# A change to a kernel

A Trainium2 kernel in Tile. Each change is traced through the code before it is run; then its result is given, and at the end why.

## The inputs

The reference program's inputs, by name, type and shape:

~~~text
x: float32 [4, 512, 512]
ctx_2048: float32 [4, 1024, 512]
mask_BxS2_bk0: bool [4, 1024]
g_xattn: float32 [2]
g_ffn: float32 [2]
L0_ffn_router_w: float32 [8, 512]
L0_ffn_wg: float32 [8, 512, 512]
L0_ffn_wu: float32 [8, 512, 512]
L0_ffn_wd: float32 [8, 512, 512]
L1_xattn_Wq: float32 [512, 512]
L1_xattn_bq: float32 [512]
L1_xattn_Wk: float32 [512, 512]
L1_xattn_bk: float32 [512]
L1_xattn_Wv: float32 [512, 512]
L1_xattn_bv: float32 [512]
L1_xattn_Wo: float32 [512, 512]
L1_xattn_bo: float32 [512]
L1_ffn_w1: float32 [8, 512, 2048]
L1_ffn_b1: float32 [8, 2048]
L1_ffn_w2: float32 [8, 2048, 512]
L1_ffn_b2: float32 [8, 512]
~~~

## The kernel

This version passes the check below. Parts that the changes do not touch are left out, as marked.

~~~python
from contextlib import ExitStack
import concourse.bass as bass
import concourse.tile as tile
from concourse import mybir
from concourse.masks import make_identity
from concourse._compat import with_exitstack
FP = mybir.dt.float32
BF = mybir.dt.bfloat16
F8 = mybir.dt.float8e4
U8 = mybir.dt.uint8
U32 = mybir.dt.uint32
AF = mybir.ActivationFunctionType
ALU = mybir.AluOpType
AX = mybir.AxisListType
PSUM = bass.MemoryType.PSUM
P = 128
# ... lines 17 to 47 left out
):
    nc = tc.nc
    B, S, D = x.shape
    M = mem.shape[1]
    E = wgT.shape[0]
    F = w1.shape[2]
    NT = S // P
    NK = D // P
    NM = M // P
    NF = F // P
    NH = 16
    HD = D // NH
    CAP = S // E
    HALF = 512
    def pool(stack, name, bufs=1, side=None, space=None):
        kw = {"name": name, "bufs": bufs}
        if side is not None:
            kw["side"] = side
        if space is not None:
            kw["space"] = space
        return stack.enter_context(tc.tile_pool(**kw))
# ... lines 69 to 72 left out
    ident_bf = const.tile([P, P], BF, tag="ident_bf", name="ident_bf")
# ... lines 74 to 79 left out
    for e in range(E):
        nc.gpsimd.memset(iota_e[:, e : e + 1], float(e))
    xs = []
    for b in range(B):
# ... lines 84 to 107 left out
    def ln_part(b, j, tag):
        if j == 0:
            mv_of[b] = stat.tile([P, NT, 2], FP, tag="mv", name=f"mv_{tag}_{b}", bufs=6)
        bn = stat.tile([P, 6], FP, tag="bn", name=f"bn_{tag}_{b}_{j}")
# ... lines 112 to 136 left out
    def ln_stats(b, tag, eng):
        mv = mv_of.pop(b)
        return mv[:, :, 0], rsqrt(mv[:, :, 1], NT, f"{tag}_{b}", eng)
# ... lines 140 to 149 left out
    NQ = B * NT
# ... lines 151 to 160 left out
    oh_all = sortp.tile([P, NQ, E], BF, tag="oh_all", name="oh_all")
# ... lines 162 to 166 left out
    earlier = sortp.tile([P, P], BF, tag="earlier", name="earlier")
# ... lines 168 to 172 left out
    ones_b = sortp.tile([P, P], BF, tag="ones_b", name="ones_b")
    nc.gpsimd.memset(ones_b, 1.0)
    room_e = sortp.tile([P, E], FP, tag="room_e", name="room_e")
    for e in range(E):
        nc.gpsimd.memset(room_e[:, e : e + 1], float(e * ROOM))
# ... lines 178 to 199 left out
    def place_of(n):
        return (n // NT + 1) % B, n % NT
    back_of = {}
    def fetch_row(back, b, j):
        t = ((b - 1) % B) * NT + j
# ... lines 205 to 209 left out
    def add_row(b, j, eng):
        xt = xs[b][:, j, :]
        eng.tensor_tensor(xt, xt, back_of.pop((b, j)), ALU.add)
# ... lines 213 to 221 left out
    memc = pool(late_stack, "memc")
# ... lines 223 to 226 left out
    def ln_tile(n, tag):
        b, j = place_of(n)
        bn = sst.tile([P, 6], FP, tag="bn", name=f"bn_{tag}_{n}")
        nc.vector.bn_stats(bn, xs[b][:, j, :])
        mv = sst.tile([P, 2], FP, tag="mv1", name=f"mv_{tag}_{n}")
        nc.vector.bn_aggr(mv, bn)
        ve = sst.tile([P, 1], FP, tag="ve1", name=f"ve_{tag}_{n}")
        nc.vector.tensor_scalar(ve, mv[:, 1:2], LN_EPS, None, ALU.add)
        lv = sst.tile([P, 1], FP, tag="lv1", name=f"lv_{tag}_{n}")
        nc.scalar.activation(lv, mv[:, 1:2], AF.Ln, bias=eps_t)
        r0 = sst.tile([P, 1], FP, tag="r01", name=f"r0_{tag}_{n}")
        nc.scalar.activation(r0, lv, AF.Exp, scale=-0.5)
        q0 = sst.tile([P, 1], FP, tag="q01", name=f"q0_{tag}_{n}")
        nc.vector.tensor_scalar(q0, r0, r0, ve, ALU.mult, ALU.mult)
        q1 = sst.tile([P, 1], FP, tag="q11", name=f"q1_{tag}_{n}")
        nc.vector.tensor_scalar(q1, q0, -0.5, 1.5, ALU.mult, ALU.add)
        rstd = sst.tile([P, 1], FP, tag=f"rs1{tag}", name=f"rstd_{tag}_{n}", bufs=4)
        nc.vector.tensor_scalar(rstd, q1, r0, None, ALU.mult)
        return mv, rstd
    def normalise_tile(dst, n, mv, rstd):
        b, j = place_of(n)
# ... lines 248 to 250 left out
    with ExitStack() as st:
        rawp = pool(st, "raw")
        wk = pool(st, "a_work", bufs=2)
        ps_s = pool(st, "a_ps_s", bufs=1, space=PSUM)
        ps_p = pool(st, "a_ps_p", bufs=2, space=PSUM)
        ps_1 = pool(st, "a_ps_1", bufs=1, space=PSUM)
        st.enter_context(
            tc.manual_schedule(engines={ET.PE, ET.Activation, ET.DVE, ET.Pool, ET.SP})
        )
        scale0 = 1.0 / float(D) ** 0.5
        mem_of, raw_of, asum_of, xn_of, xnT_of, pr_of, prT_of, s_of = (
# ... lines 262 to 265 left out
        def load_x(p):
            b = place_of(p * NT)[0]
            nc.sync.dma_start(out=xs[b], in_=x[b].rearrange("(t p) d -> p t d", p=P))
        def load_memT(p):
            b = place_of(p * NT)[0]
# ... lines 271 to 277 left out
        def load_first():
            b = place_of(0)[0]
# ... lines 280 to 284 left out
            t = memp.tile([P, NK, M], FP, tag="memT", name=f"memT_{b}", bufs=1)
            m = memp.tile([P, NM, D], FP, tag="mem", name=f"mem_{b}")
            nc.sync.dma_start(out=xs[b][:, 0, :], in_=x_0[:, 0, :])
            for h in range(M // HALF):
                for k in range(0, NK, 2):
                    nc.sync.dma_start(
                        out=t[:, k : k + 2, bass.ts(h, HALF)],
                        in_=memT_0[:, k : k + 2, bass.ts(h, HALF)],
# ... lines 293 to 300 left out
        def load_mem(p):
            b = place_of(p * NT)[0]
# ... lines 303 to 315 left out
        def set_valid(p):
# ... lines 317 to 320 left out
            else:
                junk = rawp.tile([P, NK * D], BF, tag="junk", name=f"junk_mk_{p}", bufs=1)
# ... lines 323 to 339 left out
        def weight_sum(q):
            asum = sst.tile([P, 1], FP, tag="asum", name=f"asum_{q}")
            junk = rawp.tile([P, NK * D], BF, tag="junk", name=f"junk_{q}", bufs=1)
            nc.scalar.activation(junk, raw_of[q], AF.Abs, accum_out=asum)
            asum_of[q] = asum
        def weight_scale(q):
            e, k = divmod(q, 3)
            tot = ps_1.tile([P, 512], FP, tag="tot", name=f"tot_{q}")
            nc.tensor.matmul(
                tot[:, 0:1], lhsT=ones, rhs=asum_of.pop(q), start=True, stop=True
# ... lines 350 to 359 left out
        def weight_store(q):
            e, k = divmod(q, 3)
            t = rawp.tile([P, NK * D], F8, tag="tern", name=f"t_{q}", bufs=3)
            nc.scalar.activation(t, raw_of.pop(q), AF.Copy, bias=-MAGIC, saturate=False)
# ... lines 364 to 371 left out
        def turn_x(n):
            xn = xn_of.pop(n)
            tp = ps_1.tile([P, NK, P], FP, tag="tpx", name=f"a_tp_{n}")
            for k in range(NK):
                nc.tensor.transpose(tp[:, k, :], xn[:, bass.ts(k, P)], ident)
            xnT = wk.tile([P, NK, P], FP, tag="xnT", name=f"a_xnT_{n}")
            nc.scalar.copy(xnT, tp)
            xnT_of[n] = xnT
        def scores(n):
            xnT, memT_t = xnT_of.pop(n), mem_of[n // NT][0]
            s_ps = ps_s.tile([P, M], FP, tag="s", name=f"a_s_{n}")
            for h in range(M // HALF):
                for k in range(NK):
                    nc.tensor.matmul(
                        s_ps[:, bass.ts(h, HALF)], lhsT=xnT[:, k, :],
                        rhs=memT_t[:, k, bass.ts(h, HALF)],
                        start=(k == 0), stop=(k == NK - 1),
                    )
            s_of[n] = s_ps
        def softmax(n):
# ... lines 392 to 394 left out
            nc.vector.tensor_tensor_reduce(
                out=pr, in0=s_of.pop(n), in1=bias, scale=scale0, scalar=-3.0e38,
# ... lines 397 to 403 left out
        def turn_p(n):
            pr = pr_of[n][0]
            prT = wk.tile([P, NM, P], FP, tag="prT", name=f"a_prT_{n}")
            for h in range(NM // 4):
                tp = ps_p.tile([P, 4, P], FP, tag="tp", name=f"a_tp2_{n}_{h}")
                for c in range(4):
                    nc.tensor.transpose(tp[:, c, :], pr[:, bass.ts(h * 4 + c, P)], ident)
                nc.scalar.copy(prT[:, bass.ts(h, 4), :], tp)
            prT_of[n] = prT
        def readout(n, between=None):
            prT, mem_t = prT_of.pop(n), mem_of[n // NT][1]
            o_ps = ps_1.tile([P, D], FP, tag="o", name=f"a_o_{n}")
            for c in range(NM):
# ... lines 417 to 420 left out
                if between is not None:
                    between(c)
            return o_ps
        def finish(n, o_ps):
            b, j = place_of(n)
            rr = sst.tile([P, 1], FP, tag="rr", name=f"a_rr_{n}")
            nc.vector.reciprocal(rr, pr_of.pop(n)[1])
# ... lines 428 to 432 left out
        def early_keys(ps, h, ks=range(NK)):
            for k in ks:
                nc.tensor.matmul(
                    ps[:, bass.ts(h, HALF)], lhsT=proj["k"][:, k, 0:P],
                    rhs=mem_of[B - 1][0][:, k, bass.ts(h, HALF)],
# ... lines 438 to 447 left out
        def route_2(n):
            xn, am = route_of[n]
            tp = ps_1.tile([P, NK, P], FP, tag="tpx", name=f"b_tp_{n}")
            for k in range(NK):
                nc.tensor.transpose(tp[:, k, :], xn[:, bass.ts(k, P)], ident)
            xnT = wk.tile([P, NK, P], FP, tag="bxnT", name=f"b_xnT_{n}", bufs=1)
            nc.scalar.copy(xnT, tp)
# ... lines 455 to 462 left out
            nc.vector.tensor_scalar(
                row[:, 0 : 2 * D].bitcast(BF), xn, -MAGIC, 127.0, ALU.add, ALU.min
# ... lines 465 to 488 left out
        def route_4(n):
# ... lines 490 to 504 left out
            else:
                total = sst.tile([P, E], BF, tag="oh_sum", name=f"b_ohsum_{n}")
# ... lines 507 to 520 left out
            row = route_of.pop(n)[1]
# ... lines 522 to 537 left out
        def warm(n, count):
            tot = ps_1.tile([P, 512], FP, tag="tot", name=f"tot_pe_{n}")
            for i in range(count):
                nc.tensor.matmul(
                    tot, lhsT=idle[:, 0:P], rhs=idle, start=(i == 0), stop=(i == count - 1)
                )
        idle = rawp.tile([P, 512], BF, tag="idle", name="idle_pe", bufs=1)
# ... lines 545 to 607 left out
        k0_ps = ps_s.tile([P, M], FP, tag="s", name="c_k_0")
# ... lines 609 to 616 left out
        v_all = memp.tile([P, NM, D], FP, tag="memT", name="c_v", bufs=1)
        acc_all = memp.tile([P, 4, 2, S], FP, tag="mem", name="c_acc")
        nc.scalar.activation(kT_all[:, 0, :], k0_ps, AF.Identity, bias=bk_t[:, 0:1])
    wk_t, wv_t, wq_t, wo_t = (proj[k] for k in "kvqo")
    memT_of = {0: mem_of[B - 1][0]}
    with ExitStack() as st:
        wk = pool(st, "b_work", bufs=2)
        wt_p = pool(st, "b_wt", bufs=3)
        ps_1 = pool(st, "b_ps_1", bufs=1, space=PSUM)
        ps_g = pool(st, "b_ps_g", bufs=2, space=PSUM)
        st.enter_context(
            tc.manual_schedule(engines={ET.PE, ET.Activation, ET.DVE, ET.Pool, ET.SP})
        )
        def small(shape, tag, dt=FP):
            return sortp.tile(shape, dt, tag=tag, name=f"b_{tag}")
        def per_tile(v):
            return v.unsqueeze(1).to_broadcast([P, NS, v.shape[-1]])
        def keys_0(o, n, ps, ks=range(NK)):
            for k in ks:
                nc.tensor.matmul(
                    ps, lhsT=wk_t[:, k, bass.ts(o, P)],
                    rhs=memT_of[0][:, k, bass.ts(n, HALF)],
                    start=(k == 0), stop=(k == NK - 1),
                )
            if k == NK - 1:
                nc.scalar.activation(
                    kT_all[:, o, bass.ts(n, HALF)], ps, AF.Identity, bias=bk_t[:, o : o + 1]
                )
        def values_0(c, ps, ks=range(NK)):
# ... lines 646 to 716 left out
        nc.vector.tensor_scalar(widx, expert, float(P), lane, ALU.mult, ALU.add)
# ... lines 718 to 738 left out
        def turn(src, tag, i, copy):
            tp = ps_1.tile([P, NK, P], BF, tag=f"t{tag[0]}", name=f"b_tp_{tag}_{i}")
            for k in range(NK):
                nc.tensor.transpose(tp[:, k, :], src[:, bass.ts(k, P)], ident_bf)
            dst = wk.tile([P, NK, P], BF, tag=tag, name=f"b_{tag}_{i}")
            copy(dst, tp)
            return dst
        def up(i):
            xT, w = xT_of.pop(i), wt_of[i]
            gu = []
            for m in range(2):
                ps = ps_g.tile([P, D], FP, tag=f"g{m}", name=f"b_g{m}_{i}")
# ... lines 751 to 768 left out
        def gate(i):
            r = h_of[i]
            h = wk.tile([P, D], FP, tag="h", name=f"b_h_{i}", bufs=3)
            nc.vector.tensor_tensor(h, gu_of.pop(i)[1], r, ALU.mult)
            hm = sst.tile([P, 1], FP, tag="hm", name=f"b_hm_{i}")
            nc.vector.tensor_reduce(hm, h, AX.X, ALU.max, apply_absolute_value=True)
            c1 = c_of.pop(i)
# ... lines 776 to 787 left out
        def whole_2(i):
            h, _ = h_of.pop(i)
            hi = wk.tile([P, D], BF, tag="hi", name=f"b_hi_{i}", bufs=3)
            nc.vector.tensor_scalar(hi, h, -MAGIC, 127.0, ALU.add, ALU.min)
            hi_of[i] = hi
        def down(i, hT, tag="y"):
# ... lines 794 to 796 left out
            w = wt_of.pop(i)
# ... lines 798 to 803 left out
        def store_y(i):
            y = wk.tile([P, D], FP, tag="y", name=f"b_ys_{i}", bufs=3)
            nc.scalar.activation(y, y_of.pop(i), AF.Copy, scale=cg_of.pop(i))
# ... lines 807 to 819 left out
            nc.vector.tensor_tensor(picked, ohs, per_tile(wsc[:, k]), ALU.mult)
            nc.vector.tensor_reduce(ws_all[:, k, :], picked, AX.X, ALU.add)
        mine = small([P, NQ, E], "mine")
        nc.vector.tensor_tensor(
            mine, oh_all, off.unsqueeze(1).to_broadcast([P, NQ, E]), ALU.mult
        )
        posf = small([P, NQ], "posf")
        nc.vector.tensor_reduce(posf, mine, AX.X, ALU.add)
        nc.vector.tensor_tensor(pos, posf, rank_all, ALU.add)
        terms_at = [0, 1, 2] + [i for i in range(4, NS) if i % 3]
        for i in range(-1, NS):
            if 3 <= i + 3 < NS:
                fetch(i + 3)
                fetch_w(i + 3)
            hT = None
            if 0 <= i - 3 < NS:
                hT = turn(hi_of.pop(i - 3), "hT", i - 3, nc.vector.tensor_copy)
            if 0 <= i - 4 < NS:
                store_y(i - 4)
            if 0 <= i - 2 < NS:
                whole_1(i - 2)
                whole_2(i - 2)
            if 0 <= i < NS:
                up(i)
                scales(i)
                square(i)
            if i + 1 < NS:
                row = row_of[i + 1][:, 0 : 2 * D].bitcast(BF)
                xT_of[i + 1] = turn(row, "xT", i + 1, nc.scalar.copy)
                if i == -1:
                    keys_0(1, 1, k_1b, range(2, NK))
            if i in terms_at:
                some_terms(terms_at.index(i))
            if hT is not None:
                down(i - 3, hT)
            if 0 <= i < NS:
                gate(i)
        i = NS - 1
        whole_1(i - 1)
        hT = turn(hi_of.pop(i - 2), "hT", i - 2, nc.scalar.copy)
        store_y(i - 3)
        k_2a = bank("g0", "k_2a")
        keys_0(2, 0, k_2a, range(0, 1))
        down(i - 2, hT)
        keys_0(2, 0, k_2a, range(1, 2))
        whole_1(i)
        whole_2(i - 1)
        whole_2(i)
        store_y(i - 2)
        hT = [
            turn(hi_of.pop(i - 1), "hT", i - 1, nc.vector.tensor_copy),
            turn(hi_of.pop(i), "xT", i, nc.vector.tensor_copy),
        ]
        down(i - 1, hT[0], "g1")
        down(i, hT[1], "g0")
        store_y(i - 1)
        store_y(i)
        keys_0(2, 0, k_2a, range(2, NK))
        keys_0(2, 1, bank("g1", "k_2b"))
        for j in range(NT):
            fetch_row(acc_all[:, j, 1, :], 0, j)
        def normal_0(j):
            mv, r0 = row_stats.pop(j)
            rstd = newton(mv[:, 1:2], r0, 1, f"c_{j}", nc.vector)
            nmr = stat.tile([P, 1], FP, tag="nmr1", name=f"nmr_r_{j}")
            nc.vector.tensor_scalar(nmr, mv[:, 0:1], rstd, -1.0, ALU.mult, ALU.mult)
            nc.scalar.activation(
                acc_all[:, j, 0, :], xs[0][:, j, :], AF.Identity, bias=nmr, scale=rstd
            )
        row_0(0)
        values_0(1, bank("y", "vp_1"))
        row_0(1)
        normal_0(0)
        values_0(2, bank("g0", "vp_2"))
        row_0(2)
        normal_0(1)
        row_0(3)
        normal_0(2)
        normal_0(3)
    sort_stack.close()
# ... lines 900 to 914 stand in the diff
        ET = mybir.EngineType
        st.enter_context(
            tc.manual_schedule(engines={ET.PE, ET.Activation, ET.DVE, ET.Pool})
        )
        NG = B * NK
        U = 16
        AHEAD = 21
        LAG = 4
        T0 = NG * U - AHEAD + 1
        R0 = T0 - 15
        ones_bf = big.tile([P, P], BF, tag="ones_bf", name="c_ones_bf")
        nc.gpsimd.memset(ones_bf, 1.0)
        pieces = []
        for i in range(2):
            t = big.tile([P, NT, 4, HD], BF, tag=f"pc{i}", name=f"c_pc_{i}")
            nc.gpsimd.memset(t, 0.0)
            pieces.append(t)
        kT_of = {g: kT_all[:, g % NK, :] for g in range(NG)}
        qT_of, oT_of = {}, {}
        mxn_of, mT_of, e_of, acc_of, ou_of, rec_of = {}, {}, {}, {}, {}, {}
        rstd_of, xn_of, xnT_of = {}, {}, {}
        o_bank = ps_o.tile([P, S], FP, tag="o", name="c_o")
        def load_memory(b):
            t = memc.tile([P, NK, M], FP, tag="memT", name=f"c_memT_{b}", bufs=1)
            nc.sync.dma_start(out=t, in_=memT[b].rearrange("(k p) m -> p k m", p=P))
            memT_of[b] = t
        def normal_act(tag, b, j):
            xn = wk.tile([P, D], FP, tag="xn", name=f"{tag}_xn_{b}_{j}")
            rstd, nmr = rstd_of[tag, b]
            nc.scalar.activation(
                xn, xs[b][:, j, :], AF.Identity, bias=nmr[:, j : j + 1],
                scale=rstd[:, j : j + 1],
            )
            return xn
        def row_scales(tag, b):
            mean, rstd = ln_stats(b, tag, nc.gpsimd)
            nmr = stat.tile([P, NT], FP, tag=f"nmr{tag}", name=f"nmr_{tag}_{b}", bufs=B - 1)
            nc.gpsimd.tensor_tensor(nmr, mean, rstd, ALU.mult)
            nc.gpsimd.tensor_scalar(nmr, nmr, -1.0, None, ALU.mult)
            rstd_of[tag, b] = rstd, nmr
        def normalise_q(b, j):
            if j == 0:
                xnT_of[b] = [
                    big.tile([P, 2, S], FP, tag="e", name=f"c_xnT_{b}_{i}", bufs=EB)
                    for i in range(2)
                ]
# ... lines 961 to 967 stand in the diff
                evacuate(i // by_act, xnT_of[b][i][:, :, bass.ts(j, P)], tp[:, 2 * i : 2 * i + 2, :])
# ... lines 969 to 975 stand in the diff
                        start=(k == 0), stop=(k == NK - 1),
                    )
                qT = big.tile([P, S], FP, tag="qT", name=f"c_qT_{b}_{o}", bufs=6)
                nc.vector.tensor_scalar(
                    qT, ps, bq_t[:, o : o + 1], scale1, ALU.add, ALU.mult
                )
                qT_of[b * NK + o] = qT
        open_of = {}
        def part(h):
            return range(NK) if h is None else range(2 * h, 2 * h + 2)
# ... lines 986 to 992 stand in the diff
                    ps, lhsT=wk_t[:, k, bass.ts(o, P)],
                    rhs=memT_of[b][:, k, bass.ts(n, HALF)],
                    start=(k == 0), stop=(k == NK - 1),
                )
            if h == 0:
                return
            del open_of["k", g, n]
            nc.scalar.activation(
                kT_of[g][:, bass.ts(n, HALF)], ps, AF.Identity, bias=bk_t[:, o : o + 1]
            )
# ... lines 1003 to 1009 stand in the diff
                nc.tensor.matmul(
                    ps, lhsT=memT_of[b][:, k, bass.ts(c, P)], rhs=wv_t[:, k, :],
                    start=(k == 0), stop=(k == NK - 1),
                )
            if h == 0:
                return
            del open_of["v", b, c]
# ... lines 1017 to 1023 stand in the diff
                        start=(o == 0), stop=(o == NK - 1),
                    )
                y = wk.tile([P, D], FP, tag="xn", name=f"c_y_{b}_{j}")
# ... lines 1027 to 1032 stand in the diff
            if t >= 0 and t < NG * U:
                g, k = divmod(t, U)
                c, p = divmod(k, 2)
                todo_t = (2 * p, 2 * p + 1) if t < T0 else range(4)
            u = t + AHEAD
            if u < NG * U:
                gs, ks = divmod(u, U)
                jn, ph = divmod(ks, 2)
                j, n = divmod(jn, 2)
                if ks == 0:
                    mxn_of[gs] = stat.tile(
# ... lines 1044 to 1063 stand in the diff
                    s_of[i], lhsT=qT_of[gs][r, bass.ts(j, P)],
                    rhs=kT_of[gs][r, bass.ts(n, HALF)], start=True, stop=True,
                )
            for i in todo_t:
                r = slice(i * HD, (i + 1) * HD)
                nc.tensor.matmul(
# ... lines 1070 to 1075 stand in the diff
                        [P, 2, S], FP, tag="e", name=f"c_e_{t + m // 2}", bufs=EB
                    )
                nc.scalar.activation(e_t[:, i % 2, :], t_of[i], AF.Exp)
            for i in todo_s:
                nc.vector.tensor_reduce(
                    mxn_of[gs][:, j, i, n : n + 1], s_of[i], AX.X, ALU.max
                )
        def split_maxima(g):
            mxn, pc = mxn_of.pop(g), pieces[g % 2]
            mm = stat.tile([P, NT, 4], FP, tag="cmm", name=f"c_mm_{g}")
            nc.vector.tensor_reduce(mm, mxn, AX.X, ALU.max)
            nm = stat.tile([P, NT, 4], FP, tag="cnm", name=f"c_nm_{g}")
            nc.gpsimd.tensor_scalar(nm, mm, -1.0, None, ALU.mult)
            for i in range(3):
                nc.gpsimd.tensor_copy(pc[:, :, :, i], nm)
# ... lines 1091 to 1097 stand in the diff
                )
            mT = wk.tile([P, S], BF, tag="mT", name=f"c_mT_{g}")
            nc.scalar.copy(mT, tp.rearrange("p j q -> p (j q)"))
            mT_of[g] = mT
        def weigh(g, c, h):
            b, o = divmod(g, NK)
            hs = bass.ts(h, S // 2)
            for i in range(4):
                nc.tensor.matmul(
                    o_bank[i * HD : (i + 1) * HD, hs],
                    lhsT=v_all[:, c, bass.ts(o * 4 + i, HD)],
                    rhs=e_of[g * U + 2 * c + i // 2][:, i % 2, hs],
                    start=(c == 0 and h == 0), stop=(c == NM - 1 and h == 1),
                )
            if c == NM - 1 and h == 1:
                ou_of[g] = wk.tile([P, S], FP, tag="ou", name=f"c_ou_{g}", bufs=1)
                nc.scalar.copy(ou_of[g], o_bank)
        one_chain = [g for g in range(2, NG - 2) if g not in (3, 7, 11)]
        chains = []
        def add_chunks(t):
            g, k = divmod(t, U)
            c, p = divmod(k, 2)
            if c == 0 or (g == NG - 1 and c >= NM - 2):
                return
            if c == 4 and (g not in one_chain or p == 0):
                return
            eng = nc.vector if t >= T0 else nc.gpsimd
            h = 1 if g in one_chain else c // 4
            if c == 1 or c == 5 and g not in one_chain:
                turn = chains.count(p) % 2
                chains.append(p)
                acc = acc_all[:, 2 * turn + p]
                acc_of[g, h, p] = acc
                eng.tensor_tensor(acc, e_of[t - 2], e_of[t], ALU.add)
            else:
# ... lines 1133 to 1139 stand in the diff
                    (e_of[g * U + 2 * c], e_of[g * U + 2 * c + 1]) for c in (NM - 2, NM - 1)
                ]
            for n, term in enumerate(terms):
                for i in range(4):
                    nc.tensor.matmul(
                        ps[i * HD : (i + 1) * HD, :], lhsT=ones[:, 0:HD],
                        rhs=term[i // 2][:, i % 2, :],
                        start=(n == 0), stop=(n == len(terms) - 1),
                    )
            if h == 1 and g == NG - 1:
                return ps
            if h == 0 or g in one_chain:
                rec_of[g] = wk.tile([P, S], FP, tag="rec", name=f"c_rec_{g}", bufs=1)
                nc.scalar.copy(rec_of[g], ps)
            else:
                nc.vector.tensor_tensor(rec_of[g], rec_of[g], ps, ALU.add)
        def divide(g, q):
            rq = rec_of[g][:, bass.ts(q, P)]
            nc.vector.reciprocal(rq, rq)
            if q == NT - 1:
                oT = big.tile([P, S], FP, tag="oT", name=f"c_oT_{g}", bufs=5)
                eng = nc.vector if g == NG - 2 else nc.gpsimd
                eng.tensor_tensor(oT, ou_of.pop(g), rec_of[g], ALU.mult)
                oT_of[g] = oT
        out_of, tp_of = {}, {}
        def reuse_memory():
            t = memc.tile([P, 2, NK, D], FP, tag="memT", name="c_wo_d_w", bufs=1)
            nc.sync.dma_start(out=t[:, 0], in_=WoT.rearrange("(k p) o -> p k o", p=P))
            nc.sync.dma_start(
                out=t[:, 1], in_=w1[0, :, 0:D].rearrange("(k p) f -> p k f", p=P)
            )
            xt = w3p.tile([P, NK, B, S], FP, tag="w3", name="d_xnT")
            return t[:, 0], t[:, 1], xt
        def normal_d(b, j, mean, rstd):
            xn = wk.tile([P, D], FP, tag="xn", name=f"d_xn_{b}_{j}")
            nc.vector.tensor_scalar(
                xn, xs[b][:, j, :], mean, rstd, ALU.subtract, ALU.mult
# ... lines 1177 to 1183 stand in the diff
                return tp
            leave_d(tp, b, j, eng)
        def leave_d(tp, b, j, eng):
            dst = d_xnT[:, :, b, bass.ts(j, P)]
            if eng is nc.scalar:
                nc.scalar.copy(dst, tp)
            else:
                nc.vector.tensor_copy(dst, tp)
        def ln_last(j):
            bn = stat.tile([P, 6], FP, tag="bn", name=f"bn_e_{j}")
            nc.vector.bn_stats(bn, xs[B - 1][:, j, :])
            mv = stat.tile([P, 2], FP, tag="mv1", name=f"mv_e_{j}", bufs=4)
# ... lines 1196 to 1202 stand in the diff
                    start=(o == 0), stop=False,
                )
            out_of[j] = ps
        def out_end(j):
            nc.tensor.matmul(
                out_of[j], lhsT=oT_of[NG - 1][:, bass.ts(j, P)], rhs=wo_last[:, NK - 1, :],
                start=False, stop=True,
            )
            xt = xs[B - 1][:, j, :]
            nc.vector.scalar_tensor_tensor(
                xt, out_of.pop(j), gate_x1, xt, ALU.mult, ALU.add
            )
        def divide_last(j, ps):
            q = bass.ts(j, P)
            g = NG - 1
            if j == 0:
                oT_of[g] = big.tile([P, S], FP, tag="oT", name=f"c_oT_{g}", bufs=5)
            rq = rec_of[g][:, q]
            nc.vector.tensor_tensor(rq, rq, ps[:, q], ALU.add)
            nc.vector.reciprocal(rq, rq)
            nc.vector.tensor_tensor(oT_of[g][:, q], ou_of[g][:, q], rq, ALU.mult)
        LEAD = AHEAD + 2
        early = {}
        for i, (f, args) in enumerate(
            [(project_v, (0, c)) for c in (6, 7)] + [(project_k, (3, n)) for n in range(2)]
        ):
            for h in range(2):
                if (i, h) != (0, 0):
                    early[4 * i + 2 * h - AHEAD + 1] = (f, args, h)
        stats_at = {89: ("c", 2), 121: ("d", 0), 153: ("c", 3), 185: ("d", 1), 217: ("d", 2)}
        xnT_of[0] = [
            big.tile([P, 2, S], FP, tag="e", name=f"c_xnT_0_{i}", bufs=EB) for i in range(2)
        ]
        for j in range(NT):
            xn_of[0, j] = acc_all[:, j, 0, :]
            turn_q(0, j, 2 if j < NT - 1 else 1)
# ... lines 1239 to 1244 stand in the diff
                    b = d // (NK * U)
                    normalise_q(b, j)
                d = t + LEAD + NT - j
                if d % (NK * U) == 0 and 1 <= d // (NK * U) < B:
                    turn_q(d // (NK * U), j)
            if (t + LEAD) % U == 0 and 0 <= t + LEAD < NG * U:
                g = (t + LEAD) // U
                if g >= NK:
                    for q in range(NT):
                        divide((t - 24) // U, q)
                    if t // U in one_chain:
                        acc = acc_of[t // U, 1, 0]
                        nc.vector.tensor_tensor(acc, acc, e_of[t - 1], ALU.add)
                if t in stats_at:
                    tag, b = stats_at[t]
                    for j in range(NT):
                        ln_part(b, j, tag)
                if g % NK == 0:
                    project_q(g // NK)
                if g >= NK:
                    project_k(g, 0)
                    project_k(g, 1)
            d = t - R0
            if 2 <= d < 14:
                leave_d(
                    tp_of.pop(d - 2), *divmod(d - 2, NT), (nc.vector, nc.scalar)[d % 2]
                )
            if 0 <= d < 12:
                b, j = divmod(d, NT)
                xn_of[b, j] = normal_act("d", b, j)
            if t >= -AHEAD and (t < T0 or t % 2 == 0):
                score_pairs(t)
            if t - 1 in stats_at:
                tag, b = stats_at[t - 1]
                row_scales(tag, b)
            if t in early:
                f, args, h = early[t]
                f(*args, h)
            for b, w, d in [(1, 4, t + LEAD)] + [(b, 8, t + 84 - b * NK * U) for b in (2, 3)]:
                if 0 <= d < 4 * w and d % w == 0:
                    back = (
                        acc_all[:, d // w, 0, :] if b == 1 else
                        wk.tile([P, D], FP, tag="xn", name=f"b_back_{b}_{d}")
                    )
                    fetch_row(back, b, d // w)
                if 0 <= d < 4 * w and d % w == w // 2 + 1:
                    add_row(b, d // w, nc.gpsimd)
                if b == 1 and w < d < 5 * w and d % w == 1:
                    ln_part(b, d // w - 1, "c")
                if b == 1 and d == 4 * w + 3:
                    row_scales("c", b)
            if (t + 6) % U == 0 and 0 <= (t + 6) // U < NG:
                split_maxima((t + 6) // U)
            if 0 <= t < NG * U:
                add_chunks(t)
            if (t + 2) % U == 0 and 0 <= (t + 2) // U < NG:
                turn_maxima((t + 2) // U)
            if 0 <= t - LAG < NG * U:
                g, k = divmod(t - LAG, U)
                if k == 0 and g % NK == 0 and g:
                    for c in range(NM):
                        project_v(g // NK, c)
                if t < T0:
                    weigh(g, k // 2, k % 2)
                elif t % 2 == 0:
                    weigh(g, k // 2, 0)
                    weigh(g, k // 2, 1)
            d = t - R0 - 1
            if 0 <= d < 12:
                b, j = divmod(d, NT)
                tp_of[d] = turn_d(ps_s, "s", b, j, xn_of.pop((b, j)), None)
            d = t - 2 * LAG
            if 0 <= d < NG * U - 1 and (d % U == 15 or d % U == 7 and d // U not in one_chain):
                sum_chunks(d // U, d % U // 8)
            if (t + LEAD) % (NK * U) == (NK - 1) * U and 0 <= t:
                b = (t + LEAD) // (NK * U) + 1
                if b < B:
                    load_memory(b)
            d = t - 24
            if d >= 0 and d % U < NT and d // U in (0, NG - 3, NG - 2):
                divide(d // U, d % U)
            d = t - 29
            if 0 <= d < (NG - 1) * U and d % (NK * U) == (NK - 1) * U:
                project_out(d // (NK * U))
            if t == NG * U - 38:
                wo_last, w1_first, d_xnT = reuse_memory()
            if t == NG * U - 49:
                nc.vector.tensor_scalar(bo_t, bo_t, gate_x1, None, ALU.mult)
            d = t - (NG * U - 48)
            if 0 <= d < 4 * NT and d % 4 == 0:
                xt = xs[B - 1][:, d // 4, :]
                nc.gpsimd.tensor_tensor(xt, xt, bo_t, ALU.add)
        out_begin(0)
        ps = sum_chunks(NG - 1, 1)
# ... lines 1339 to 1342 left out
        xn = normal_d(B - 1, 0, *ln_last(0))
# ... lines 1344 to 1348 left out
        turn_d(ps_s, "s", B - 1, 0, xn, nc.scalar)
# ... lines 1350 to 1352 left out
    with ExitStack() as st:
        wp = pool(st, "d_w", bufs=8)
        wk = pool(st, "d_work", bufs=2)
        ps_t = pool(st, "d_ps_t", bufs=2, space=PSUM)
        ps_h = pool(st, "d_ps_h", bufs=3, space=PSUM)
        ps_o = pool(st, "d_ps_o", bufs=2, space=PSUM)
# ... lines 1359 to 1361 left out
        for j in range(1, NT):
            xn = normal_d(B - 1, j, *ln_last(j))
            turn_d(ps_t, "tp", B - 1, j, xn, (nc.vector, nc.scalar)[j % 2])
        for e in range(E):
            w1c, w2c = [], []
            for n in range(NW):
# ... lines 1368 to 1370 left out
                t = wp.tile([P, NK, FW], FP, tag="w", name=f"d_w1_{e}_{n}")
# ... lines 1372 to 1375 left out
            for n in range(NW):
                t = wp.tile([P, NF // NW, D], FP, tag="w", name=f"d_w2_{e}_{n}")
# ... lines 1378 to 1383 left out
            hT = wk.tile([P, NF, B * CAP], FP, tag="hT", name=f"d_hT_{e}")
            for f in range(NF):
                ps = ps_h.tile([P, 512], FP, tag="h", name=f"d_h_{e}_{f}")
                n, fo = divmod(f, NF // NW)
                for k in range(NK):
                    nc.tensor.matmul(
                        ps[:, 0 : B * CAP],
# ... lines 1391 to 1394 left out
                nc.scalar.activation(
                    hT[:, f, :], ps[:, 0 : B * CAP], AF.Gelu, bias=b1_t[:, e, f : f + 1]
# ... lines 1397 to 1399 left out
            rows = slice(r0, r0 + CAP)
            for half in range(B * CAP // P):
                last = e == E - 1 and half == B * CAP // P - 1
                for o in ((slice(0, D // 2), slice(D // 2, D)) if last else (slice(0, D),)):
                    ps = ps_o.tile([P, D], FP, tag="o", name=f"d_o_{e}_{half}_{o.start}")
# ... lines 1405 to 1412 left out
                    elif half == 0:
                        nc.vector.tensor_scalar(b2_t, b2_t, gate_f1, None, ALU.mult)
                        for b in range(B):
# ... lines 1416 to 1428 left out
def kernel(**inputs):
# ... lines 1430 to 1432 left out
    a = {k: np.asarray(v) for k, v in inputs.items()}
    E, _, F = a["L1_ffn_w1"].shape
# ... lines 1435 to 1458 left out
    arrays = {f"in_{k}": np.ascontiguousarray(v) for k, v in arrays.items()}
    nc = bacc.Bacc("TRN2", target_bir_lowering=False, num_devices=1)
    args = [
        nc.dram_tensor(k, v.shape, mybir.dt.from_np(v.dtype), kind="ExternalInput").ap()
        for k, v in arrays.items()
    ]
    args.append(nc.dram_tensor("out_0", a["x"].shape, FP, kind="ExternalOutput").ap())
# ... lines 1466 to 1469 left out
~~~

## The check

Each version is built for the chip and then run in the instruction-level simulator with its race detector on. The run must end, and the outputs must be finite and agree with the reference within bounds. A version can fail by a data race, a semaphore race, a deadlock, NaN or inf, wrong values, a read of memory that it has not written, or a refusal by the build. The simulator fills memory that was never written with NaN and refuses most reads of bytes that still belong to an earlier tile. Tile gives a tile its slot at its first write; tiles of one tag take their slots in the order in which the code first writes them, while other ready work may be reordered; a deadlock over slots is found when the kernel is built. The race detector takes semaphore waits and drains, with what follows from them, as order. Queue order serves between TensorE's matmuls and transposes, except in the row-tile case below; on another engine it does not order a compute instruction's write after an earlier compute instruction's read, whatever the distance. It also counts as data races, when nothing orders them, two engines on one PSUM bank and 32-partition quadrant, reads included; two matmuls from different row tiles of one tiling mode into one bank and quadrant; and two Pool instructions in which different Q7 cores both read or both write the same 16 partitions, the cores being counted from each operand's start partition. A wait on an engine's compute instruction covers its earlier compute instructions. Most reads of SBUF or PSUM bytes last written under another tensor's name are refused, padding included.

## Change 1, to the kernel above

~~~diff
--- before.py
+++ after.py
@@ -900,15 +900,15 @@
     with ExitStack() as st:
         big = pool(st, "c_big")
         wk = pool(st, "c_work", bufs=2)
-        class Ring:
+        class Places:
             def __init__(self, pool_, count):
-                self.pool_, self.count, self.given = pool_, count, 0
-            def tile(self, shape, dtype, tag, name):
+                self.pool_, self.until, self.now, self.given = pool_, [0.0] * count, -1e3, 0
+            def tile(self, shape, dtype, name, until=1.2):
                 self.given += 1
-                return self.pool_.tile(
-                    shape, dtype, tag=f"{tag}{self.given % self.count}", name=name, bufs=1
-                )
-        ps_s = ps_t = Ring(pool(st, "c_ps_r", bufs=1, space=PSUM), 7)
+                k = min(range(len(self.until)), key=lambda k: self.until[k])
+                self.until[k] = self.now + until + 1e-4 * self.given
+                return self.pool_.tile(shape, dtype, tag=f"s{k}", name=name, bufs=1)
+        ps_s = Places(pool(st, "c_ps_r", bufs=1, space=PSUM), 7)
         ps_o = pool(st, "c_ps_o", bufs=1, space=PSUM)
         scale1 = 1.0 / float(HD) ** 0.5
         EB = 9
@@ -961,7 +961,7 @@
             xn_of[b, j] = normal_act("c", b, j)
         def turn_q(b, j, by_act=1):
             xn = xn_of.pop((b, j))
-            tp = ps_s.tile([P, 4, P], FP, tag="s", name=f"c_tpx_{b}_{j}")
+            tp = ps_s.tile([P, 4, P], FP, name=f"c_tpx_{b}_{j}")
             for k in range(NK):
                 nc.tensor.transpose(tp[:, k, :], xn[:, bass.ts(k, P)], ident)
             for i in range(2):
@@ -969,7 +969,7 @@
         def project_q(b):
             xnT = xnT_of.pop(b)
             for o in range(NK):
-                ps = ps_s.tile([P, 512], FP, tag="s", name=f"c_q_{b}_{o}")
+                ps = ps_s.tile([P, 512], FP, name=f"c_q_{b}_{o}")
                 for k in range(NK):
                     nc.tensor.matmul(
                         ps, lhsT=wq_t[:, k, bass.ts(o, P)], rhs=xnT[k // 2][:, k % 2, :],
@@ -986,7 +986,9 @@
         def project_k(g, n, h=None):
             b, o = divmod(g, NK)
             if h != 1:
-                open_of["k", g, n] = ps_s.tile([P, 512], FP, tag="s", name=f"c_k_{g}_{n}")
+                open_of["k", g, n] = ps_s.tile(
+                    [P, 512], FP, name=f"c_k_{g}_{n}", until=1.2 if h is None else 3.5
+                )
             ps = open_of["k", g, n]
             for k in part(h):
                 nc.tensor.matmul(
@@ -1003,7 +1005,7 @@
         def project_v(b, c, h=None, ps=None):
             if h != 1:
                 open_of["v", b, c] = ps or ps_s.tile(
-                    [P, 512], FP, tag="s", name=f"c_vp_{b}_{c}"
+                    [P, 512], FP, name=f"c_vp_{b}_{c}", until=1.2 if h is None else 3.5
                 )
             ps = open_of["v", b, c]
             for k in part(h):
@@ -1017,7 +1019,7 @@
             nc.scalar.copy(v_all[:, c, :], ps)
         def project_out(b):
             for j in range(NT):
-                ps = ps_s.tile([P, 512], FP, tag="s", name=f"c_out_{b}_{j}")
+                ps = ps_s.tile([P, 512], FP, name=f"c_out_{b}_{j}")
                 for o in range(NK):
                     nc.tensor.matmul(
                         ps, lhsT=oT_of[b * NK + o][:, bass.ts(j, P)], rhs=wo_t[:, o, :],
@@ -1027,6 +1029,21 @@
                 nc.vector.tensor_tensor(y, ps, bo_t, ALU.add)
                 nc.vector.scalar_tensor_tensor(
                     xs[b][:, j, :], y, gate_x1, xs[b][:, j, :], ALU.mult, ALU.add
+                )
+        begun_of = {}
+        def begin_t(t, heads, ahead):
+            return {
+                i: ps_s.tile(
+                    [P, S], FP, name=f"c_t_{t}_{i}", until=ahead + 1.05 + 0.31 * m
+                )
+                for m, i in enumerate(heads)
+            }
+        def add_maxima(t, t_of, qs, start):
+            for i, tile_ in t_of.items():
+                r = slice(i * HD, i * HD + 3)
+                nc.tensor.matmul(
+                    tile_[:, qs], lhsT=ones_bf[r, :], rhs=mT_of[t // U][r, qs],
+                    start=start, stop=False,
                 )
         def score_pairs(t):
             todo_t = todo_s = ()
@@ -1044,20 +1061,17 @@
                         [P, NT, 4, 2], FP, tag="cmxn", name=f"c_mxn_{gs}"
                     )
                 todo_s = (2 * ph, 2 * ph + 1)
-            s_of, t_of = {}, {}
-            for kind, i in (
-                [("s", i) for i in todo_s[:1]] + [("t", i) for i in todo_t]
-                + [("s", i) for i in todo_s[1:]]
-            ):
-                if kind == "s":
-                    s_of[i] = ps_s.tile([P, HALF], FP, tag="s", name=f"c_s_{u}_{i}")
-                else:
-                    t_of[i] = ps_t.tile([P, S], FP, tag="s", name=f"c_t_{t}_{i}")
-            for i in todo_t:
-                r = slice(i * HD, i * HD + 3)
-                nc.tensor.matmul(
-                    t_of[i], lhsT=ones_bf[r, :], rhs=mT_of[g][r, :], start=True, stop=False
-                )
+            s_of = {}
+            begun = t in begun_of
+            t_of = begun_of.pop(t, {})
+            for n_, i in enumerate(todo_s):
+                s_of[i] = ps_s.tile(
+                    [P, HALF], FP, name=f"c_s_{u}_{i}", until=(0.97, 1.34)[n_]
+                )
+            if not begun:
+                t_of = begin_t(t, todo_t, 0)
+            if todo_t:
+                add_maxima(t, t_of, slice(S // 2 if begun else 0, S), not begun)
             for i in todo_s:
                 r = slice(i * HD, (i + 1) * HD)
                 nc.tensor.matmul(
@@ -1070,6 +1084,10 @@
                     t_of[i], lhsT=kT_of[g][r, bass.ts(c, P)], rhs=qT_of[g][r, :],
                     start=False, stop=True,
                 )
+            if 0 <= t < R0 - 1 and (t + 1) % U:
+                heads = [i for i in range(4) if i not in todo_t]
+                begun_of[t + 1] = begin_t(t + 1, heads, 1)
+                add_maxima(t + 1, begun_of[t + 1], slice(0, S // 2), True)
             for m, i in enumerate(todo_t):
                 if m % 2 == 0:
                     e_of[t + m // 2] = e_t = big.tile(
@@ -1091,7 +1109,7 @@
                 if i < 2:
                     nc.gpsimd.tensor_tensor(nm, nm, pc[:, :, :, i], ALU.subtract)
         def turn_maxima(g):
-            tp = ps_s.tile([P, NT, P], BF, tag="s", name=f"c_mtp_{g}")
+            tp = ps_s.tile([P, NT, P], BF, name=f"c_mtp_{g}")
             for j in range(NT):
                 nc.tensor.transpose(
                     tp[:, j, :], pieces[g % 2][:, j].rearrange("p i d -> p (i d)"), ident_bf
@@ -1133,7 +1151,9 @@
                 acc = acc_of[g, h, p]
                 eng.tensor_tensor(acc, acc, e_of[t], ALU.add)
         def sum_chunks(g, h):
-            ps = ps_s.tile([P, S], FP, tag="s", name=f"c_sum_{g}_{h}")
+            ps = ps_s.tile(
+                [P, S], FP, name=f"c_sum_{g}_{h}", until=20.0 if g == NG - 1 and h == 1 else 1.3
+            )
             terms = [(acc_of[g, h, 0], acc_of[g, h, 1])]
             if g == NG - 1 and h == 1:
                 terms += [
@@ -1177,7 +1197,10 @@
             )
             return xn
         def turn_d(pool_, tag, b, j, xn, eng):
-            tp = pool_.tile([P, NK, P], FP, tag=tag, name=f"d_tp_{b}_{j}")
+            if pool_ is ps_s:
+                tp = ps_s.tile([P, NK, P], FP, name=f"d_tp_{b}_{j}", until=1.6)
+            else:
+                tp = pool_.tile([P, NK, P], FP, tag=tag, name=f"d_tp_{b}_{j}")
             for k in range(NK):
                 nc.tensor.transpose(tp[:, k, :], xn[:, bass.ts(k, P)], ident)
             if eng is None:
@@ -1196,7 +1219,7 @@
             nc.vector.bn_aggr(mv, bn)
             return mv[:, 0:1], rsqrt(mv[:, 1:2], 1, f"e_{j}", nc.vector)
         def out_begin(j):
-            ps = ps_s.tile([P, 512], FP, tag="s", name=f"c_out_{B - 1}_{j}")
+            ps = ps_s.tile([P, 512], FP, name=f"c_out_{B - 1}_{j}", until=20.0)
             for o in range(NK - 1):
                 nc.tensor.matmul(
                     ps, lhsT=oT_of[NG - NK + o][:, bass.ts(j, P)], rhs=wo_last[:, o, :],
@@ -1239,6 +1262,7 @@
             if j == 1:
                 project_v(0, 6, 0, o_bank)
         for t in range(-LEAD, NG * U + LAG):
+            ps_s.now = float(t)
             for j in range(NT):
                 d = t + LEAD + NT + 1 - j
                 if d % (NK * U) == 0 and 1 <= d // (NK * U) < B:
~~~

### Trace

**Step 1. The diff in order.**
- `Ring` becomes `Places`: seven tags `s0`..`s6`, `bufs=1` each. The tag is chosen at the `tile()` call as the one with the smallest `until`. `ps_t` is no longer bound here.
- `turn_q`, `project_q`, `project_out` and `turn_maxima` drop `tag` and take the default `until=1.2`.
- `project_k` and `project_v`: 1.2 when whole, 3.5 when halved.
- New `begun_of`, `begin_t`, `add_maxima`: `c_t_*` banks may be opened one trip early.
- `score_pairs`: takes the opened banks, writes the second column half of the maxima, and opens those of `t + 1` with columns 0 to S/2.
- `sum_chunks`: 1.3 or 20. `turn_d`: 1.6 for `ps_s`. `out_begin`: 20.
- The loop sets `ps_s.now = float(t)`.

**Step 2. Constants.** A head row slice is `i * HD` with four heads per 128 partitions, so HD = 32, and with NH = 16, D = 512 and NK = 4. `o_bank` is `[P, S]` in one bank, so S = 512 and NT = 4. `stats_at` and `for b in (2, 3)` fit B = 4. Then NG = 16, T0 = 256 - 21 + 1 = 236, R0 = 221, LEAD = 23. Space: seven one-bank tags plus `o_bank` make eight banks, exactly PSUM.

**Step 3. Do the split maxima accumulate properly?** At trip t the first half is written with `start=True` over columns 0 to 255. The Trainium skill's PSUM page says that the flag clears the bits of the whole bank on the written quadrants, so columns 256 to 511 have clear bits. At t+1 `add_maxima(..., slice(256, 512), False)` overwrites them and sets their bits. The K matmul with `start=False` then adds to all 512 columns. Values come out as before: `start=not begun` gives the full-width `True` form otherwise.

**Step 4. Row tiles.** Head i uses `ones_bf[i*32 : i*32+3]` and `kT_of[g][r]` with r starting at 32i. Both writes into `c_t_t_i` come from row tile i, so no pair of different row tiles meets within one bank. Queue order on TensorE serves for them.

**Step 5. Are the right heads opened?** For t = 0, `todo_t` = (0, 1) and heads = [2, 3]. At t = 1, p = 1 and `todo_t` = (2, 3): they match. The guard `(t + 1) % U` keeps t+1 in one g, so `mT_of[(t+1)//U]` is already there. The last opened trip is 220, below T0, where trips still handle two heads. For t < 0, `begin_t(t, (), 0)` returns an empty dictionary. `begun` is false at t = 0, so the full width is written with `start=True`. No unwritten column follows.

**Step 6. The start of the loop.** Before it `now` is -1000, so those untils are near -998.8 and are used first. A halved projection opened at t closes at t+2 and asks for t+3.5. At t < 0 each trip takes two scores and few others, so seven tags leave room. The last `early` key is 12 + 2 - 21 + 1 = -6, before any `c_t` bank is opened.

**Step 7. An ordinary middle trip.** At t = 20 two scores are taken with untils near 20.97 and 21.34, then two banks for trip 21 with 22.05 and 22.36. With the two banks for trip 20 that is six of seven. Trip 21's scores take the smallest untils, which are below 22. Nothing open is chosen.

**Step 8. A trip with many takes: can an open bank have the smallest `until`?** The block under `(t + LEAD) % U == 0` stands before `score_pairs(t)`. With LEAD = 23 it runs at t = 9, 25, 41, and so on. At t = 9, g = 2: neither `g % NK == 0` nor `g >= NK`. At t = 25, g = 3: neither again. At t = 41, t + LEAD = 64 and g = 4: both hold. So `project_q(1)` takes four tiles, then `project_k(4, 0)` and `project_k(4, 1)` take one each: six in a row.

State on entry: `score_pairs(40)` met `0 <= 40 < 220` and 41 % 16 = 9, so it opened `c_t_41_2` and `c_t_41_3` and wrote their first halves. Their untils are 40 + 1 + 1.05 = 42.05 and 42.36, plus 1e-4 times `given`. By then `given` is some hundreds, so a few hundredths are added.

The other five tags: trip 40's `c_t` pair, taken at 39, carries 41.05 and 41.36. Its scores have 40.97 and 41.34; `turn_q(1, 3)` at t = 40 (40 + 23 + 4 - 3 = 64) has 41.2, though tags may have been reused among these. All five lie below 41.5. After `score_pairs(40)` no further tile is taken: 42 % 16 is not 0, t - 8 = 32 is not a `sum_chunks` phase, and `project_v` and `project_out` are not due. At t = 41 `turn_q` is not due either, since 41 + 27 - j = 64 needs j = 4.

**Step 9. The six takes at t = 41.** Each gets `until` = 41 + 1.2 + 1e-4·given, about 42.2 plus the same few hundredths.
- Takes 1 to 4 (`c_q_1_0` to `c_q_1_3`): four of the five low tags.
- Take 5 (`c_k_4_0`): the fifth low tag.
- Take 6 (`c_k_4_1`): the choices are now 42.05+ (`c_t_41_2`), 42.36+ (`c_t_41_3`) and five at 42.2+. Since `given` only grows, 42.05 plus the earlier term is the smallest. The tag of `c_t_41_2` is chosen.

**Step 10. Is that tag free by then?** `c_t_41_2` has had its first half written at trip 40. Its remaining accesses are the second-half maxima matmul, the K matmul and the `Exp`, all issued in `score_pairs(41)`, after `project_k(4, 1)`. The tag has `bufs=1`. The first matmul of `c_k_4_1` needs the slot released, which needs that `Exp`, which needs PE matmuls standing behind it. `tc.manual_schedule` names `ET.PE`, so the PE queue keeps code order. The cycle is closed: PE waits on a release that only later PE instructions can bring about. Could another engine break it? No, the Activation `Exp` reads what those later matmuls write.

**Step 11. The remaining places.** `turn_d` asks 1.6 for a tile left about two trips later, but `begun` banks stop at trip 220, and a later clash would come after trip 41. The 20.0 for `out_begin` and the last sum keeps them out of choice. The lines left out among 1339 to 1352 may call `ps_s`; nothing is taken from them.

**Step 12. Weighing.** The split accumulation and row tiles hold. The fault is in choosing a place: six takes in trip 41 against five free tags, with 1.2 above the opened bank's 1.05. It rests on printed lines and fixed numbers, recurs at t = 105 and 169, and needs no unlucky timing. The slot cycle is expected to be reported when the kernel is built, as a deadlock, before any values exist.

Verdict before the run: it deadlocks (chance of passing: 5 in 100).

### Result

The version deadlocked.

~~~text
DeadlockException: Deadlock detected!
Tile c_memT_1_5329 (needed by I-5330, InstDMACopy from kernel.py::939) is waiting for a slot of tag 'memT' of pool 'memc' (bufs=1); all of that tag's slots are held by memT_0_1521.
Tile c_s_6_0_4592 (needed by I-4594, InstMatmult from kernel.py::1077) is waiting for a slot of tag 's0' of pool 'c_ps_r' (bufs=1); all of that tag's slots are held by c_vp_0_7_4588.
If the tiles on a line above must be live at the same time, raise bufs= for their tag or give some of them another tag.
  line 1490, in kernel: with tile.TileContext(nc) as tc:
~~~

## Trying a fix

The second line of the message has c_s_6_0 waiting for s0, held by c_vp_0_7. `[0.0] * count` marks unused tags as busy until 0, while a take at `now` -1000 or -23 sets a negative value, so `min` keeps returning s0. `project_v(0, 7, 0)` opens c_vp_0_7 at t = -16 with until about -12.5, still the smallest. At t = -15 c_s_6_0 takes s0, but the second half stands at t = -14, behind it on PE. The memT line waits on PE readers behind that stall. Unused tags must start below -1000. Step 8's fault is hidden behind it: at t = 41, 105 and 169 six takes at 1.2 pass the opened bank's 1.05. Takes closed before `score_pairs` need less than 0.97, so that both scores differ too.

~~~diff
--- before.py
+++ after.py
@@ -903,5 +903,5 @@
         class Places:
             def __init__(self, pool_, count):
-                self.pool_, self.until, self.now, self.given = pool_, [0.0] * count, -1e3, 0
+                self.pool_, self.until, self.now, self.given = pool_, [-1e4] * count, -1e3, 0
             def tile(self, shape, dtype, name, until=1.2):
                 self.given += 1
@@ -970,5 +970,5 @@
             xnT = xnT_of.pop(b)
             for o in range(NK):
-                ps = ps_s.tile([P, 512], FP, name=f"c_q_{b}_{o}")
+                ps = ps_s.tile([P, 512], FP, name=f"c_q_{b}_{o}", until=0.9)
                 for k in range(NK):
                     nc.tensor.matmul(
@@ -988,5 +988,5 @@
             if h != 1:
                 open_of["k", g, n] = ps_s.tile(
-                    [P, 512], FP, name=f"c_k_{g}_{n}", until=1.2 if h is None else 3.5
+                    [P, 512], FP, name=f"c_k_{g}_{n}", until=0.9 if h is None else 3.5
                 )
             ps = open_of["k", g, n]
~~~

Unused tags now go first, so the halved projections outlast the scores around them. At t = 41 the sixth take reuses a finished projection at 41.9 rather than the opened 42.05; both scores and the next pair then find distinct tags. A trip that is not begun needs at most six of seven. Eight value takes at t = 68 stay below the opened 70.05. PSUM remains eight banks. The left-out closing lines and the newly reached race checks are the remaining risk. Chance of passing: 87 in 100.

The patched version passed the check.

The run confirms the first fault gone and shows no second one, though the version was not run on a chip. The patch cures the fault for the check. It adds no order and keeps the split maxima; the 0.9 hunks were not run alone, so they are not proven. Against the trip 41 clash a larger `until` in `begin_t`, above the 1.2 of the six takes, should also serve; it would leave the first fault. "Unused tags must start below -1000" is false: anything below about -998.8 goes first. "Takes closed before `score_pairs` need less than 0.97" is too strict: below 1.05 already keeps them off the opened bank. Two scores on one place only wait for each other, since the first score's `tensor_reduce` is on DVE and needs nothing behind the second score's matmul; trips -21 to -16 put both on `s0` and were ordered.

## Why change 1 failed

A place is safe to choose only if no remaining access of its holder stands behind the new tile's first write in the PE queue, or waits on an instruction that does, because `manual_schedule` fixes that queue and each place has `bufs=1`. That comes from the code and the message. Estimates that rank every bank still open, within a trip or across trips, above every finished one secure this, as long as a finished one is left. The old `Ring` rotated through seven tags, whatever the time, and opened no `c_t` bank a trip early.

On a chip. The build stops while the instructions are being ordered, so no program exists and nothing reaches a chip.

The trace in hindsight. The outcome came by a wrong cause: steps 8 to 10 decided it at trip 41, but ordering already stops at trip -15. Step 6 is false: "seven tags leave room". From 0.0 starts only `s0` is used there. Step 8's list "t = 9, 25, 41" omits -23 and -7, where `0 <= t + LEAD` also holds. Step 11 is false: "left about two trips later"; `turn_d` for index m runs at R0 + 1 + m and `leave_d` at R0 + 2 + m, one trip later. The trip 41 clash recounts correctly and is a second fault, which no run showed alone. The patched version removes it together with the first. The lines left out among 1339 to 1352 stayed unseen.

To carry over. When a change picks buffers by the smallest expected release time, compare the initial values with the first clock values, negative ones included, and run the first picks by hand up to the first buffer held open across trips.
